# Load and store pacing on the sync queue, with a shorter load-ahead and matching reordering of Pool adds and Vector statistics

A Trainium2 kernel in raw Bass, reviewed for correctness before it was run.

## The reference

~~~python
import numpy as np
import jax
import jax.numpy as jnp
def _softmax(x, axis=-1):
    return jax.nn.softmax(x, axis=axis)
def _gelu(x):
    return jax.nn.gelu(x, approximate=True)
def _silu(x):
    return jax.nn.silu(x)
def _sigmoid(x):
    return jax.nn.sigmoid(x)
def _layernorm(x, axis=-1, eps=1e-05):
    m = jnp.mean(x, axis=axis, keepdims=True)
    v = jnp.var(x, axis=axis, keepdims=True)
    return (x - m) / jnp.sqrt(v + eps)
def _scatter_add(tgt, idx, src, axis=0):
    return tgt.at[idx].add(src)
def _segment_sum(src, seg, n):
    return jax.ops.segment_sum(src, seg, n)
kernel_name = 'mk_conv_preact_d1_conv_nchw256_r4_00f009'
def setup_inputs(seed: int=0):
    np.random.seed(seed)
    _w = jnp.asarray
    def _rec_inputs():
        import jax
        import jax.numpy as jnp
        _gk = jax.random.key(seed)
        x = -0.0002091 + 1 * jax.random.normal(jax.random.fold_in(_gk, 1), (32, 64, 56, 56), jnp.float32)
        return x
    x = _rec_inputs()
    def _L0_conv_setup():
        import jax, jax.numpy as jnp
        import numpy as np
        BOUND = 1.0
        key = jax.random.key(seed)
        kx, kw = jax.random.split(key)
        x = jax.random.normal(kx, (32, 64, 56, 56), dtype=jnp.float32)
        fan_in = 64 * 3 * 3
        fan_out = 64 * 3 * 3
        std = 2.0 * np.sqrt(2.0 / (fan_in + fan_out))
        W = jax.random.normal(kw, (64, 64, 3, 3), dtype=jnp.float32) * std
        return {'x': x, 'W': W}
    _L0_conv_all = _L0_conv_setup()
    _L0_conv_in = {k: v for k, v in _L0_conv_all.items() if k in ('W',)}
    del _L0_conv_all
    return {'x': x, 'L0_conv_W': _L0_conv_in['W']}
def reference(x, L0_conv_W):
    import jax
    import jax.numpy as jnp
    def _L0_conv_ref(x, W):
        import jax, jax.numpy as jnp
        import numpy as np
        BOUND = 1.0
        cw = jnp.clip(W, -BOUND, BOUND)
        bw = cw + jax.lax.stop_gradient(jnp.sign(W) - cw)
        out = jax.lax.conv_general_dilated(x, bw, window_strides=(1, 1), padding=((1, 1), (1, 1)), dimension_numbers=('NCHW', 'OIHW', 'NCHW'))
        return out
    def _gn(v, G=32, eps=1e-05):
        B_, C_, H_, W_ = v.shape
        g = v.reshape(B_, G, C_ // G, H_, W_)
        m = jnp.mean(g, axis=(2, 3, 4), keepdims=True)
        s = jnp.var(g, axis=(2, 3, 4), keepdims=True)
        return ((g - m) / jnp.sqrt(s + eps)).reshape(v.shape)
    def _ln_c(v, eps=1e-06):
        m = jnp.mean(v, axis=1, keepdims=True)
        s = jnp.var(v, axis=1, keepdims=True)
        return (v - m) / jnp.sqrt(s + eps)
    def _ln_t(v, eps=1e-05):
        m = jnp.mean(v, axis=-1, keepdims=True)
        s = jnp.var(v, axis=-1, keepdims=True)
        return (v - m) / jnp.sqrt(s + eps)
    def _to_tokens(v):
        B_, C_, H_, W_ = v.shape
        return v.reshape(B_, C_, H_ * W_).transpose(0, 2, 1)
    def _from_tokens(t, like):
        B_, C_, H_, W_ = like.shape
        return t.transpose(0, 2, 1).reshape(B_, C_, H_, W_)
    x = x + _L0_conv_ref(_gn(x), L0_conv_W)
    return x
_drawn_inputs = setup_inputs
def setup_inputs(seed=0):
    import zlib
    import numpy as np
    out = dict(_drawn_inputs(seed))
    spreads = {}
    factors = {}
    for name, (base, spread) in spreads.items():
        noise = np.random.default_rng([zlib.crc32(name.encode()), seed]).standard_normal(out[name].shape)
        drawn = base * np.exp(spread * noise) if base else spread * noise
        out[name] = jnp.asarray(drawn.astype(out[name].dtype))
    for name, factor in factors.items():
        out[name] = (out[name] * factor).astype(out[name].dtype)
    return out
~~~

## The kernel before

This version passed the check below.

~~~python
from contextlib import ExitStack
from dataclasses import dataclass
import concourse.bass as bass
from concourse import mybir
F32 = mybir.dt.float32
F16 = mybir.dt.float16
ALU = mybir.AluOpType
ACT = mybir.ActivationFunctionType
GROUPS = 32
EPS = 1e-5
SCALE = 2.0 ** 9
QUARTER = 0.25 / SCALE ** 2
XRING = 8
HRING = 3
NRING = 2
AHEAD = 4
WARM_UP = 17
KEEP_WARM = 4
WINOGRAD = (3, 6, 9, 12, 14)
LOW, HIGH, ALL = slice(0, 64), slice(64, 128), slice(0, 128)
@dataclass(frozen=True)
class Block:
    pair: int
    unit: int
    bank: int
    away: bool
    first: int
    rows: int
    product: int | None = None
    @property
    def halfway(self):
        return 9 if self.product is None else 3
def conv_preact_kernel(nc: bass.Bass, x: bass.AP, w: bass.AP, out: bass.AP):
    B, C, H, W = x.shape
    CO, _, KH, KW = w.shape
    assert 2 * C == 128 and CO == C and C // GROUPS == 2 and KH == KW == 3 and H == W == 56 and B % 2 == 0
    assert (C // GROUPS) * H * W * SCALE ** 2 < 65504.0 ** 2
    HW = H * W
    TAPS = KH * KW
    BR = 7
    BN = BR * W
    STAT = 448
    NSTAT = HW // STAT
    NP = B // 2
    LAST = NP - 1
    WROW, WROWS = 25, 18
    WPAIRS = WROWS // 2
    WN = WPAIRS * W
    def home_units(k):
        if k == LAST:
            return [[(0, 7), (14, 7)], [(28, 7), (42, 4)], [(50, 3)]]
        if k in WINOGRAD:
            return [[(WROW + WROWS, 7), (WROW + WROWS + 7, 6)], [2, 1], [0, 3]]
        return [[(0, 7), (14, 7)], [(28, 7), (42, 7)]]
    def away_units(k):
        if k == LAST:
            return [[(7, 7), (21, 7)], [(35, 7), (46, 4)], [(53, 3)]]
        if k in WINOGRAD:
            return [[(0, 8), (8, 8)], [(16, 9)]]
        return [[(7, 7), (21, 7)], [(35, 7), (49, 7)]]
    def home_before(k):
        return sum(len(home_units(i)) for i in range(k))
    def away_before(k):
        return sum(len(away_units(i)) for i in range(k))
    def home_blocks_before(k, i=0):
        return (sum(len(u) for j in range(k) for u in home_units(j))
                + sum(len(u) for u in home_units(k)[:i]) if k < NP else sum(len(u) for j in range(k) for u in home_units(j)))
    def away_blocks_before(k, i=0):
        return (sum(len(u) for j in range(k) for u in away_units(j))
                + sum(len(u) for u in away_units(k)[:i]) if k < NP else sum(len(u) for j in range(k) for u in away_units(j)))
    def blocks_of(k, away):
        out = []
        for i, unit in enumerate(away_units(k) if away else home_units(k)):
            u = (away_before(k) if away else home_before(k)) + i
            for j, what in enumerate(unit):
                bank = 2 * (u % 2) + j + (4 if away else 0)
                if isinstance(what, int):
                    out.append(Block(k, u, bank, away, WROW, WROWS, what))
                else:
                    out.append(Block(k, u, bank, away, *what))
        return out
    def by_scalar(k, i):
        return k != LAST and i == (0 if k in WINOGRAD else 1)
    AWAY = [(k, i) for k in range(NP) for i in range(len(away_units(k)))]
    def moves_before(u):
        return sum(by_scalar(*AWAY[v]) for v in range(u))
    def aways_before(u):
        return sum(0 if by_scalar(k, i) else len(away_units(k)[i]) if k == LAST and i else 1 for k, i in AWAY[:u])
    def winograd_before(k):
        return sum(p < k for p in WINOGRAD)
    def chunks(k):
        if k < 2:
            return [(0, 15), (15, 29), (29, 43), (43, 56)]
        if k in WINOGRAD:
            return [(0, 26), (42, 56)]
        return [(0, 29), (29, 56)]
    def chunks_before(k):
        return sum(len(chunks(i)) for i in range(k))
    def chunks_by(k, c):
        return chunks_before(k) + c
    PIECES = [(0, 16), (16, 32), (32, 48), (48, 56)]
    NPIECE = len(PIECES)
    with ExitStack() as ctx:
        def sb(name, shape, dt):
            return ctx.enter_context(nc.sbuf_tensor(name, shape, dt))
        def sem(name):
            return ctx.enter_context(nc.semaphore(name))
        xbuf = sb("xbuf", [128, XRING, HW], F32)
        xnorm = sb("xnorm", [128, NRING, HW], F32)
        halves = sb("halves", [128, HRING, 2, HW], F16)
        moved = sb("moved", [128, 2, 2 * 8 * W], F32)
        lines = sb("lines", [128, 4 * WN], F32)
        line_halves = sb("line_halves", [128, 2, 4 * WN], F16)
        lines_norm = sb("lines_norm", [128, 4 * WN], F32)
        w_products = sb("w_products", [128, 3, KW, CO], F16)
        w_outer = sb("w_outer", [128, KW, CO], F16)
        w_raw = sb("w_raw", [CO, C * TAPS], F32)
        w_sign = sb("w_sign", [CO, C * TAPS], F16)
        w_taps = sb("w_taps", [128, KH, KW, CO], F16)
        ident = sb("ident", [CO, CO], F16)
        filler = sb("filler", [128, 448], F16)
        stats = sb("stats", [128, 2 * NSTAT, 6], F32)
        own = sb("own", [128, 2], F32)
        var, std, inv, dev, eps, warm = [sb(name, [128, 1], F32)
                                         for name in ("var", "std", "inv", "dev", "eps", "warm")]
        coef = sb("coef", [128, XRING, 3], F32)
        psum = ctx.enter_context(nc.psum_tensor("psum", [128, 8, 512], F32))
        loaded = [[sem(f"loaded{s}_{p}") for p in range(NPIECE)] for s in range(XRING)]
        stored = [sem(f"stored{s}") for s in range(XRING)]
        w_loaded = sem("w_loaded")
        w_signed = sem("w_signed")
        ident_step = sem("ident_step")
        filler_ready = sem("filler_ready")
        eps_ready = sem("eps_ready")
        w_turned = sem("w_turned")
        w_ready = sem("w_ready")
        blocks_ready = sem("blocks_ready")
        coef_step = sem("coef_step")
        var_ready = sem("var_ready")
        std_ready = sem("std_ready")
        coef_ready = sem("coef_ready")
        xnorm_early = sem("xnorm_early")
        hi_early = sem("hi_early")
        lo_early = sem("lo_early")
        xnorm_ready = sem("xnorm_ready")
        hi_ready = sem("hi_ready")
        lo_ready = sem("lo_ready")
        lines_made = sem("lines_made")
        line_hi_ready = sem("line_hi_ready")
        line_lo_ready = sem("line_lo_ready")
        line_norm_ready = sem("line_norm_ready")
        outer_ready = sem("outer_ready")
        products_ready = sem("products_ready")
        product_added = sem("product_added")
        home_conv = sem("home_conv")
        away_conv = sem("away_conv")
        home_done = sem("home_done")
        away_done = sem("away_done")
        move_done = sem("move_done")
        add_done = sem("add_done")
        def at(t, a, b):
            return t[:, a * W:b * W]
        def both(t, k):
            return t[2 * k:2 * k + 2].rearrange("b c h w -> (b c) (h w)")
        block = ctx.enter_context(nc.Block())
        ORDER = sorted(range(TAPS), key=lambda t: (abs(t // KW - 1), abs(t % KW - 1)))
        TAP_ROWS = [1, 0, 2]
        DIFF, STEP, SUM = slice(0, 2 * WN), slice(2 * WN, 3 * WN), slice(3 * WN, 4 * WN)
        def landed(k):
            return 16 * (k // XRING + 1)
        def start_load(eng, k, n):
            a, b = PIECES[n]
            eng.dma_start(at(xbuf[:, k % XRING, :], a, b), at(both(x, k), a, b)).then_inc(loaded[k % XRING][n], 16)
        @block.sync
        def _(sp):
            for k in range(AHEAD):
                for n in range(NPIECE):
                    start_load(sp, k, n)
                if k == 0:
                    sp.dma_start(w_raw[:], w.rearrange("o c h w -> o (c h w)")).then_inc(w_loaded, 16)
            def store(k, a, b):
                sp.dma_start(at(both(out, k), a, b), at(xbuf[:, k % XRING, :], a, b)).then_inc(stored[k % XRING], 16)
            def wait_away(k, i):
                u = away_before(k) + i
                if by_scalar(k, i):
                    sp.wait_ge(add_done, moves_before(u + 1))
                else:
                    sp.wait_ge(away_done, 2 * aways_before(u + 1))
            def store_unit(k, i):
                if k in WINOGRAD:
                    if i == 0:
                        wait_away(k, 0)
                        store(k, 0, 16)
                        sp.wait_ge(home_done, home_before(k) + 1)
                        store(k, WROW + WROWS, H)
                    else:
                        wait_away(k, 1)
                        store(k, 16, WROW)
                        sp.wait_ge(home_done, home_before(k) + 3)
                        store(k, WROW, WROW + WROWS)
                    return
                sp.wait_ge(home_done, home_before(k) + i + 1)
                wait_away(k, i)
                store(k, 28 * i, 28 * i + 14)
                store(k, 28 * i + 14, 28 * i + 28)
            def load_ahead(k, n):
                new = k + AHEAD
                if new < NP:
                    if k in WINOGRAD:
                        sp.wait_ge(away_conv, away_blocks_before(k) + min(n, 3))
                    else:
                        sp.wait_ge(away_conv, away_blocks_before(k) + n)
                    start_load(sp, new, n - 1)
            for k in range(NP):
                if k >= 1:
                    store_unit(k - 1, 1)
                if XRING <= k + AHEAD < NP:
                    sp.wait_ge(stored[(k + AHEAD) % XRING], 64 * ((k + AHEAD) // XRING))
                load_ahead(k, 1)
                load_ahead(k, 2)
                store_unit(k, 0)
                load_ahead(k, 3)
                load_ahead(k, 4)
            for n, (first, rows) in enumerate(((28, 14), (42, 8), (50, 6))):
                sp.wait_ge(home_done, home_before(LAST) + 2 + n)
                sp.wait_ge(away_done, 2 * (aways_before(away_before(LAST) + 1) + 1 + n))
                store(LAST, first, first + rows)
            for k in range(NP - XRING, NP):
                sp.wait_ge(stored[k % XRING], 64 * (k // XRING + 1) + (16 if k == NP - 1 else 0))
        @block.gpsimd
        def _(pool):
            nc.gpsimd.memset(ident[:], 0.0).then_inc(ident_step, 1)
            pool.wait_ge(ident_step, 1)
            nc.gpsimd.affine_select(out=ident[:], in_=ident[:], compare_op=ALU.not_equal, fill=1.0,
                                    base=0, pattern=[[-1, CO]], channel_multiplier=1).then_inc(ident_step, 1)
            def lo(k, c):
                a, b = chunks(k)[c]
                pool.wait_ge(xnorm_ready, chunks_by(k, c))
                pool.wait_ge(hi_ready, chunks_by(k, c))
                nc.gpsimd.tensor_tensor(at(halves[:, k % HRING, 1, :], a, b), at(xnorm[:, k % NRING, :], a, b),
                                        at(halves[:, k % HRING, 0, :], a, b), ALU.subtract).then_inc(lo_ready, 1)
            def add_away(k, i):
                u = away_before(k) + i
                m = moves_before(u)
                pool.wait_ge(move_done, 2 * (m + 1))
                slot = xbuf[:, k % XRING, :]
                if k in WINOGRAD:
                    first = away_units(k)[i][0][0]
                    rows = sum(n for _, n in away_units(k)[i])
                    away, part = at(slot, first, first + rows), moved[:, m % 2, 0:rows * W]
                else:
                    away = at(slot, 28 * i, 28 * i + 28).rearrange("p (n m) -> p n m", m=2 * BN)[:, :, BN:]
                    part = moved[:, m % 2, 0:2 * BN].rearrange("p (n m) -> p n m", m=BN)
                nc.gpsimd.tensor_tensor(away, away, part, ALU.add).then_inc(add_done, 1)
            def make_lines(k):
                s = k % XRING
                for n in (1, 2):
                    pool.wait_ge(loaded[s][n], landed(k))
                if winograd_before(k):
                    pool.wait_ge(line_norm_ready, 2 * winograd_before(k))
                pairs_of_rows = at(xbuf[:, s, :], WROW, WROW + WROWS).rearrange("p (r m) -> p r m", m=2 * W)
                odd, even = pairs_of_rows[:, :, 0:W], pairs_of_rows[:, :, W:]
                nc.gpsimd.tensor_tensor(lines[:, STEP].rearrange("p (r w) -> p r w", w=W), even, odd,
                                        ALU.subtract).then_inc(lines_made, 1)
                nc.gpsimd.tensor_tensor(lines[:, DIFF], at(xbuf[:, s, :], WROW - 1, WROW + WROWS - 1),
                                        at(xbuf[:, s, :], WROW + 1, WROW + WROWS + 1), ALU.subtract).then_inc(lines_made, 1)
                nc.gpsimd.tensor_tensor(lines[:, SUM].rearrange("p (r w) -> p r w", w=W), odd, even,
                                        ALU.add).then_inc(lines_made, 1)
            def lo_lines(k):
                n = winograd_before(k)
                if n:
                    pool.wait_ge(home_conv, home_blocks_before(WINOGRAD[n - 1], 3))
                for i, some in enumerate((slice(0, 3 * WN), SUM)):
                    pool.wait_ge(line_hi_ready, 2 * n + i + 1)
                    pool.wait_ge(line_norm_ready, 2 * n + i + 1)
                    nc.gpsimd.tensor_tensor(line_halves[:, 1, some], lines_norm[:, some], line_halves[:, 0, some],
                                            ALU.subtract).then_inc(line_lo_ready, 1)
            def weights_of_products():
                pool.wait_ge(w_ready, KH)
                middle, above, below = (w_taps[:, n] for n in range(KH))
                nc.gpsimd.tensor_tensor(w_outer[:], above, below, ALU.add).then_inc(outer_ready, 1)
                nc.gpsimd.tensor_scalar(w_products[:, 2], below, -1.0, 0.0, ALU.mult, ALU.add).then_inc(products_ready, 1)
                pool.wait_ge(outer_ready, 1)
                nc.gpsimd.tensor_tensor(w_products[:, 0], w_outer[:], middle, ALU.add).then_inc(products_ready, 1)
                nc.gpsimd.tensor_tensor(w_products[:, 1], w_outer[:], middle, ALU.subtract).then_inc(products_ready, 1)
            for k in range(NP):
                if k >= 2 and k - 2 not in WINOGRAD:
                    add_away(k - 2, 1)
                for c in range(len(chunks(k))):
                    if (k, c) != (0, 0):
                        lo(k, c)
                if k == 0:
                    weights_of_products()
                if k + 1 in WINOGRAD:
                    make_lines(k + 1)
                if k in WINOGRAD:
                    lo_lines(k)
                if k - 1 in WINOGRAD:
                    add_away(k - 1, 0)
            if LAST - 1 not in WINOGRAD:
                add_away(LAST - 1, 1)
        @block.scalar
        def _(act):
            act.wait_ge(eps_ready, 1)
            nc.scalar.activation(warm[:], eps[:], ACT.Sqrt, bias=eps[:])
            act.wait_ge(w_loaded, 16)
            nc.scalar.sign(w_sign[:], w_raw[:]).then_inc(w_signed, 1)
            def deviation(k):
                act.wait_ge(var_ready, k + 1)
                nc.scalar.activation(std[:], own[:, 1:2], ACT.Sqrt, bias=eps[:], scale=QUARTER).then_inc(std_ready, 1)
            def normalise(k, c):
                a, b = chunks(k)[c]
                s = k % XRING
                nc.scalar.activation(at(xnorm[:, k % NRING, :], a, b), at(xbuf[:, s, :], a, b), ACT.Identity,
                                     bias=coef[:, s, 1:2], scale=coef[:, s, 0:1]).then_inc(xnorm_ready, 1)
            def hi(k, c):
                a, b = chunks(k)[c]
                s = k % XRING
                nc.scalar.activation(at(halves[:, k % HRING, 0, :], a, b), at(xbuf[:, s, :], a, b), ACT.Identity,
                                     bias=coef[:, s, 1:2], scale=coef[:, s, 0:1]).then_inc(hi_ready, 1)
            def move_away(k, i):
                u = away_before(k) + i
                m = moves_before(u)
                bank = 4 + 2 * (u % 2)
                act.wait_ge(away_conv, away_blocks_before(k, i + 1))
                if m >= 2:
                    act.wait_ge(add_done, m - 1)
                unit = away_units(k)[i]
                size = unit[0][1] * W
                for here, there in ((LOW, HIGH), (HIGH, LOW)):
                    nc.scalar.mul(moved[here, m % 2, 0:len(unit) * size].rearrange("p (n m) -> p n m", m=size),
                                  psum[there, bank:bank + len(unit), 0:size], 1.0 / SCALE).then_inc(move_done, 1)
            def line_upper(k):
                n = winograd_before(k)
                s = k % XRING
                act.wait_ge(lines_made, 3 * n + 2)
                if n:
                    act.wait_ge(home_conv, home_blocks_before(WINOGRAD[n - 1], 3))
                nc.scalar.activation(line_halves[:, 0, 0:3 * WN], lines[:, 0:3 * WN], ACT.Identity,
                                     scale=coef[:, s, 0:1]).then_inc(line_hi_ready, 1)
                if n:
                    act.wait_ge(line_lo_ready, 2 * n)
                nc.scalar.activation(lines_norm[:, 0:3 * WN], lines[:, 0:3 * WN], ACT.Identity,
                                     scale=coef[:, s, 0:1]).then_inc(line_norm_ready, 1)
                act.wait_ge(lines_made, 3 * n + 3)
                nc.scalar.activation(line_halves[:, 0, SUM], lines[:, SUM], ACT.Identity,
                                     bias=coef[:, s, 2:3], scale=coef[:, s, 0:1]).then_inc(line_hi_ready, 1)
                nc.scalar.activation(lines_norm[:, SUM], lines[:, SUM], ACT.Identity,
                                     bias=coef[:, s, 2:3], scale=coef[:, s, 0:1]).then_inc(line_norm_ready, 1)
            deviation(0)
            def w_copy(n):
                nc.scalar.copy(w_taps[:, n], psum[:, n, 0:KW * CO].rearrange("p (t o) -> p t o", o=CO)).then_inc(w_ready, 1)
            act.wait_ge(w_turned, 1)
            for n in range(KH):
                w_copy(n)
            for k in range(NP):
                if k >= 2 and k - 2 not in WINOGRAD:
                    move_away(k - 2, 1)
                act.wait_ge(coef_ready, 3 * (k + 1))
                if k >= HRING:
                    act.wait_ge(home_conv, home_blocks_before(k - HRING + 1))
                    act.wait_ge(away_conv, away_blocks_before(k - HRING + 1))
                if k >= NRING:
                    act.wait_ge(lo_ready, chunks_before(k - NRING + 1) - 1)
                for c in range(len(chunks(k))):
                    if (k, c) != (0, 0):
                        hi(k, c)
                        normalise(k, c)
                if k in WINOGRAD:
                    line_upper(k)
                if k + 1 < NP:
                    deviation(k + 1)
                if k - 1 in WINOGRAD:
                    move_away(k - 1, 0)
            if LAST - 1 not in WINOGRAD:
                move_away(LAST - 1, 1)
        @block.vector
        def _(dve):
            nc.vector.memset(eps[:], EPS * QUARTER).then_inc(eps_ready, 1)
            nc.vector.memset(filler[:], 1.0).then_inc(filler_ready, 1)
            def pair_stats(k, some):
                s = k % XRING
                for n in some:
                    if n % 2 == 0:
                        dve.wait_ge(loaded[s][n // 2], landed(k))
                    nc.vector.bn_stats(stats[:, n, :], xbuf[:, s, n * STAT:(n + 1) * STAT]).then_inc(blocks_ready, 1)
            def aggregate(k):
                dve.wait_ge(blocks_ready, NSTAT * (k + 1))
                nc.vector.stream_shuffle(stats[:, NSTAT:2 * NSTAT, :], stats[:, 0:NSTAT, :],
                                         [i ^ 1 for i in range(32)]).then_inc(coef_step, 1)
                dve.wait_ge(coef_step, 4 * k + 1)
                nc.vector.bn_aggr(own[:], stats[:]).then_inc(var_ready, 1)
                dve.wait_ge(var_ready, k + 1)
                nc.vector.tensor_scalar(var[:], own[:, 1:2], QUARTER, EPS * QUARTER,
                                        ALU.mult, ALU.add).then_inc(coef_step, 1)
            def scale(k):
                s = k % XRING
                dve.wait_ge(std_ready, k + 1)
                nc.vector.reciprocal(inv[:], std[:]).then_inc(coef_step, 1)
                dve.wait_ge(coef_step, 4 * k + 3)
                nc.vector.tensor_scalar(dev[:], var[:], inv[:], std[:], ALU.mult, ALU.add).then_inc(coef_step, 1)
                dve.wait_ge(coef_step, 4 * k + 4)
                nc.vector.reciprocal(coef[:, s, 0:1], dev[:]).then_inc(coef_ready, 1)
                dve.wait_ge(coef_ready, 3 * k + 1)
                nc.vector.tensor_scalar(coef[:, s, 1:2], own[:, 0:1], -1.0, coef[:, s, 0:1],
                                        ALU.mult, ALU.mult).then_inc(coef_ready, 1)
                nc.vector.tensor_scalar(coef[:, s, 2:3], own[:, 0:1], -2.0, coef[:, s, 0:1],
                                        ALU.mult, ALU.mult).then_inc(coef_ready, 1)
            def early_chunk():
                a, b = chunks(0)[0]
                dve.wait_ge(coef_ready, 2)
                nc.vector.tensor_scalar(at(halves[:, 0, 0, :], a, b), at(xbuf[:, 0, :], a, b),
                                        coef[:, 0, 0:1], coef[:, 0, 1:2], ALU.mult, ALU.add).then_inc(hi_early, 1)
                nc.vector.tensor_scalar(at(xnorm[:, 0, :], a, b), at(xbuf[:, 0, :], a, b),
                                        coef[:, 0, 0:1], coef[:, 0, 1:2], ALU.mult, ALU.add).then_inc(xnorm_early, 1)
                dve.wait_ge(hi_early, 1)
                dve.wait_ge(xnorm_early, 1)
                nc.vector.tensor_tensor(at(halves[:, 0, 1, :], a, b), at(xnorm[:, 0, :], a, b),
                                        at(halves[:, 0, 0, :], a, b), ALU.subtract).then_inc(lo_early, 1)
            def add_rows(k, bank, first, rows):
                part = at(xbuf[:, k % XRING, :], first, first + rows)
                return nc.vector.scalar_tensor_tensor(part, psum[:, bank, 0:rows * W], 1.0 / SCALE, part, ALU.mult, ALU.add)
            def add_home(k, i):
                u = home_before(k) + i
                bank = 2 * (u % 2)
                dve.wait_ge(home_conv, home_blocks_before(k, i + 1))
                if k in WINOGRAD:
                    (first, rows), (second, fewer) = home_units(k)[i]
                    add_rows(k, bank, first, rows)
                    add_rows(k, bank + 1, second, fewer).then_inc(home_done, 1)
                    return
                both_rows = at(xbuf[:, k % XRING, :], 28 * i, 28 * i + 28).rearrange("p (n m) -> p n m", m=2 * BN)[:, :, 0:BN]
                nc.vector.scalar_tensor_tensor(both_rows, psum[:, bank:bank + 2, 0:BN], 1.0 / SCALE, both_rows,
                                               ALU.mult, ALU.add).then_inc(home_done, 1)
            def add_away(k, i):
                u = away_before(k) + i
                bank = 4 + 2 * (u % 2)
                dve.wait_ge(away_conv, away_blocks_before(k, i + 1))
                if k in WINOGRAD:
                    first, rows = away_units(k)[i][0]
                    part, made = at(xbuf[:, k % XRING, :], first, first + rows), psum[:, bank, 0:rows * W]
                else:
                    part = at(xbuf[:, k % XRING, :], 28 * i, 28 * i + 28).rearrange("p (n m) -> p n m", m=2 * BN)[:, :, BN:]
                    made = psum[:, bank:bank + 2, 0:BN]
                for here, there in ((LOW, HIGH), (HIGH, LOW)):
                    nc.vector.scalar_tensor_tensor(part[here], made[there], 1.0 / SCALE,
                                                   part[here], ALU.mult, ALU.add).then_inc(away_done, 1)
            def add_last(n, home, away):
                dve.wait_ge(home_conv, home_blocks_before(LAST, 1) + n + 1)
                add_rows(LAST, home.bank, home.first, home.rows).then_inc(home_done, 1)
                dve.wait_ge(away_conv, away_blocks_before(LAST, 1) + n + 1)
                part = at(xbuf[:, LAST % XRING, :], away.first, away.first + away.rows)
                for here, there in ((LOW, HIGH), (HIGH, LOW)):
                    nc.vector.scalar_tensor_tensor(part[here], psum[there, away.bank, 0:away.rows * W], 1.0 / SCALE,
                                                   part[here], ALU.mult, ALU.add).then_inc(away_done, 1)
            def add_product(k, row, bank, factor):
                part = at(xbuf[:, k % XRING, :], WROW, WROW + WROWS).rearrange("p (r m) -> p r m", m=2 * W)[:, :, row * W:(row + 1) * W]
                made = psum[:, bank, 0:WN].rearrange("p (r w) -> p r w", w=W)
                return nc.vector.scalar_tensor_tensor(part, made, factor / SCALE, part, ALU.mult, ALU.add)
            def add_inner(k):
                bank = 2 * ((home_before(k) + 1) % 2)
                n = winograd_before(k)
                dve.wait_ge(home_conv, home_blocks_before(k, 1) + 1)
                add_product(k, 0, bank, 0.5).then_inc(product_added, 1)
                add_product(k, 1, bank, -0.5).then_inc(product_added, 1)
                dve.wait_ge(home_conv, home_blocks_before(k, 1) + 2)
                dve.wait_ge(product_added, 3 * n + 1)
                add_product(k, 0, bank + 1, 0.5).then_inc(product_added, 1)
                dve.wait_ge(product_added, 3 * n + 2)
                add_product(k, 1, bank + 1, 0.5).then_inc(home_done, 1)
            def add_outer(k):
                bank = 2 * ((home_before(k) + 2) % 2)
                dve.wait_ge(home_conv, home_blocks_before(k, 3))
                dve.wait_ge(product_added, 3 * (winograd_before(k) + 1))
                add_product(k, 0, bank, 1.0)
                dve.wait_ge(home_done, home_before(k) + 2)
                add_product(k, 1, bank + 1, 1.0).then_inc(home_done, 1)
            for k in range(2):
                pair_stats(k, range(NSTAT))
                aggregate(k)
                scale(k)
                if k == 0:
                    early_chunk()
            for k in range(NP):
                if 1 <= k < NP - 1:
                    scale(k + 1)
                if k >= 1 and k - 1 not in WINOGRAD:
                    add_home(k - 1, 1)
                if k - 1 in WINOGRAD:
                    add_outer(k - 1)
                    add_away(k - 1, 1)
                if 1 <= k < NP - 2:
                    pair_stats(k + 2, range(NSTAT))
                add_home(k, 0)
                if k not in WINOGRAD:
                    add_away(k, 0)
                if k == 0:
                    pair_stats(2, range(NSTAT))
                if k < NP - 2:
                    aggregate(k + 2)
                if k in WINOGRAD:
                    add_inner(k)
            for n, (home, away) in enumerate(zip(blocks_of(LAST, False)[2:], blocks_of(LAST, True)[2:])):
                add_last(n, home, away)
        @block.tensor
        def _(pe):
            def warm(rounds):
                for _ in range(rounds):
                    for n, (lanes, cols) in enumerate(((LOW, LOW), (HIGH, HIGH), (LOW, HIGH), (HIGH, LOW))):
                        pe.matmul(psum[cols, 3 + 4 * (n // 2), 0:448], filler[lanes, 0:CO], filler[lanes, :],
                                  start=True, stop=True)
            pe.wait_ge(loaded[0][0], 16)
            pe.wait_ge(filler_ready, 1)
            warm(WARM_UP)
            pe.wait_ge(ident_step, 2)
            pe.wait_ge(w_signed, 1)
            turned = w_sign[:].rearrange("o (c t) -> o t c", t=TAPS)
            for n, ky in enumerate(TAP_ROWS):
                for kx in range(KW):
                    for lanes in (LOW, HIGH):
                        mm = pe.matmul(psum[lanes, n, kx * CO:(kx + 1) * CO],
                                       turned[:, ky * KW + kx, :], ident[:], start=True, stop=True)
            mm.then_inc(w_turned, 1)
            warm(KEEP_WARM)
            def wait_bank(b):
                if b.unit < 2:
                    return
                if not b.away:
                    pe.wait_ge(home_done, b.unit - 1)
                elif by_scalar(*AWAY[b.unit - 2]):
                    pe.wait_ge(move_done, 2 * moves_before(b.unit - 1))
                else:
                    pe.wait_ge(away_done, 2 * aways_before(b.unit - 1))
            def last_chunk(b):
                k = b.pair
                return next(n for n, (a, z) in enumerate(chunks(k)) if min(b.first + b.rows, H - 1) < z)
            def wait_upper(b):
                k = b.pair
                if b.product is None:
                    if (k, last_chunk(b)) == (0, 0):
                        pe.wait_ge(hi_early, 1)
                    else:
                        pe.wait_ge(hi_ready, chunks_by(k, last_chunk(b)))
                else:
                    pe.wait_ge(products_ready, 3)
                    pe.wait_ge(line_hi_ready, 2 * winograd_before(k) + (2 if b.product == 1 else 1))
            def wait_lower(b):
                k = b.pair
                if b.product is not None:
                    pe.wait_ge(line_lo_ready, 2 * winograd_before(k) + (2 if b.product == 1 else 1))
                elif (k, last_chunk(b)) == (0, 0):
                    pe.wait_ge(lo_early, 1)
                else:
                    pe.wait_ge(lo_ready, chunks_by(k, last_chunk(b)))
            def step(b, n):
                half, m = divmod(n, b.halfway)
                if n == 0:
                    wait_bank(b)
                    wait_upper(b)
                    if b == blocks_of(0, False)[0]:
                        pe.wait_ge(w_ready, 1)
                if (n, b) == (KW, blocks_of(0, False)[0]):
                    pe.wait_ge(w_ready, KH)
                if n == b.halfway:
                    wait_lower(b)
                first_step, last_step = n == 0, n == 2 * b.halfway - 1
                for lanes, cols in ((LOW, HIGH), (HIGH, LOW)) if b.away else ((LOW, LOW), (HIGH, HIGH)):
                    if b.product is None:
                        t = ORDER[m]
                        dy, dx = t // KW - 1, t % KW - 1
                        r0, r1 = max(b.first, -dy), min(b.first + b.rows, H - dy)
                        outs = psum[cols, b.bank, (r0 - b.first) * W:(r1 - b.first) * W].rearrange("p (h w) -> p h w", w=W)
                        ins = at(halves[lanes, b.pair % HRING, half, :], r0 + dy, r1 + dy).rearrange("p (h w) -> p h w", w=W)
                        weights = w_taps[lanes, TAP_ROWS.index(dy + 1), dx + 1, :]
                    else:
                        dx = (0, -1, 1)[m]
                        outs = psum[cols, b.bank, 0:WN].rearrange("p (h w) -> p h w", w=W)
                        if b.product in (0, 3):
                            both_rows = line_halves[lanes, half, DIFF].rearrange("p (h m) -> p h m", m=2 * W)
                            ins = both_rows[:, :, 0:W] if b.product == 0 else both_rows[:, :, W:]
                        else:
                            ins = line_halves[lanes, half, STEP if b.product == 2 else SUM].rearrange("p (h w) -> p h w", w=W)
                        if b.product == 0:
                            weights = w_taps[lanes, TAP_ROWS.index(0), dx + 1, :]
                        else:
                            weights = w_products[lanes, b.product - 1, dx + 1, :]
                    left, right = max(0, -dx), min(W, W - dx)
                    mm = pe.matmul(outs[:, :, left:right], weights, ins[:, :, left + dx:right + dx],
                                   start=first_step, stop=last_step)
                if last_step:
                    mm.then_inc(away_conv if b.away else home_conv, 1)
            def columns(b):
                return b.rows * W if b.product is None else WN
            for k in range(NP):
                home, away = blocks_of(k, False), blocks_of(k, True)
                home_time = away_time = 0
                h = a = home_step = away_step = 0
                if k == 0:
                    for half in range(2):
                        for here, there in zip(home[:2], away[:2]):
                            for n in range(half * TAPS, (half + 1) * TAPS):
                                step(here, n)
                                step(there, n)
                    h = a = 2
                while h < len(home) or a < len(away):
                    if h < len(home) and (a == len(away) or home_time <= away_time):
                        step(home[h], home_step)
                        home_time += columns(home[h])
                        h, home_step = (h, home_step + 1) if home_step + 1 < 2 * home[h].halfway else (h + 1, 0)
                    else:
                        step(away[a], away_step)
                        away_time += columns(away[a])
                        a, away_step = (a, away_step + 1) if away_step + 1 < 2 * away[a].halfway else (a + 1, 0)
_INS = ["x", "L0_conv_W"]
def kernel(**inputs):
    import numpy as _np
    import concourse.bacc as _bacc
    from concourse import mybir as _mybir
    from concourse.bass_utils import run_bass_kernel_spmd as _run
    nc = _bacc.Bacc("TRN2", target_bir_lowering=False, num_devices=1)
    arrays, args = {}, []
    for name in _INS:
        a = _np.ascontiguousarray(inputs[name])
        arrays[f"in_{name}_dram"] = a
        args.append(nc.dram_tensor(f"in_{name}_dram", a.shape, _mybir.dt.from_np(a.dtype), kind="ExternalInput").ap())
    shape = tuple(inputs["x"].shape)
    args.append(nc.dram_tensor("out_0_dram", shape, _mybir.dt.float32, kind="ExternalOutput").ap())
    conv_preact_kernel(nc, *args)
    r = _run(nc, [arrays], core_ids=[0])
    return r.results[0]["out_0_dram"]
~~~

## The change

The sync engine now keeps only about three transfers in flight. Every load from pair 1 on and every store but the last three is appended to a list `ended`, and a new transfer issued by `load` or `paced_store` first waits for the one three places back. Loads run three pairs ahead instead of four, are issued two pieces at a time, and alternate with the stores. The Winograd pairs store in four differently cut pieces. On Pool, the away add moves behind the lower halves of a Winograd pair, and on Vector the statistics of pair 3 are split around the adds of pair 1, so that each engine does first what the next one needs.

~~~diff
--- before.py
+++ after.py
@@ -12,9 +12,9 @@
 QUARTER = 0.25 / SCALE ** 2
 XRING = 8
 HRING = 3
 NRING = 2
-AHEAD = 4
+AHEAD = 3
 WARM_UP = 17
 KEEP_WARM = 4
 WINOGRAD = (3, 6, 9, 12, 14)
 LOW, HIGH, ALL = slice(0, 64), slice(64, 128), slice(0, 128)
@@ -172,56 +172,67 @@
             a, b = PIECES[n]
             eng.dma_start(at(xbuf[:, k % XRING, :], a, b), at(both(x, k), a, b)).then_inc(loaded[k % XRING][n], 16)
         @block.sync
         def _(sp):
-            for k in range(AHEAD):
-                for n in range(NPIECE):
-                    start_load(sp, k, n)
-                if k == 0:
-                    sp.dma_start(w_raw[:], w.rearrange("o c h w -> o (c h w)")).then_inc(w_loaded, 16)
+            for n in range(NPIECE):
+                start_load(sp, 0, n)
+            sp.dma_start(w_raw[:], w.rearrange("o c h w -> o (c h w)")).then_inc(w_loaded, 16)
+            for n in range(NPIECE):
+                start_load(sp, 1, n)
+            ended = [(loaded[1][n], 16) for n in range(NPIECE)]
+            def load(k, n):
+                sp.wait_ge(*ended[-3])
+                start_load(sp, k, n)
+                ended.append((loaded[k % XRING][n], landed(k)))
             def store(k, a, b):
                 sp.dma_start(at(both(out, k), a, b), at(xbuf[:, k % XRING, :], a, b)).then_inc(stored[k % XRING], 16)
             def wait_away(k, i):
                 u = away_before(k) + i
                 if by_scalar(k, i):
                     sp.wait_ge(add_done, moves_before(u + 1))
                 else:
                     sp.wait_ge(away_done, 2 * aways_before(u + 1))
+            stores = [0] * XRING
+            def paced_store(k, a, b):
+                sp.wait_ge(*ended[-3])
+                store(k, a, b)
+                stores[k % XRING] += 16
+                ended.append((stored[k % XRING], stores[k % XRING]))
             def store_unit(k, i):
                 if k in WINOGRAD:
                     if i == 0:
-                        wait_away(k, 0)
-                        store(k, 0, 16)
                         sp.wait_ge(home_done, home_before(k) + 1)
-                        store(k, WROW + WROWS, H)
-                    else:
-                        wait_away(k, 1)
-                        store(k, 16, WROW)
-                        sp.wait_ge(home_done, home_before(k) + 3)
-                        store(k, WROW, WROW + WROWS)
+                        paced_store(k, WROW + WROWS, H)
+                        return
+                    wait_away(k, 0)
+                    paced_store(k, 0, 16)
+                    sp.wait_ge(home_done, home_before(k) + 3)
+                    wait_away(k, 1)
+                    paced_store(k, 16, WROW + 9)
+                    paced_store(k, WROW + 9, WROW + WROWS)
                     return
                 sp.wait_ge(home_done, home_before(k) + i + 1)
                 wait_away(k, i)
-                store(k, 28 * i, 28 * i + 14)
-                store(k, 28 * i + 14, 28 * i + 28)
-            def load_ahead(k, n):
+                paced_store(k, 28 * i, 28 * i + 14)
+                paced_store(k, 28 * i + 14, 28 * i + 28)
+            for n in range(NPIECE):
+                load(2, n)
+            for k in range(NP):
                 new = k + AHEAD
                 if new < NP:
-                    if k in WINOGRAD:
-                        sp.wait_ge(away_conv, away_blocks_before(k) + min(n, 3))
-                    else:
-                        sp.wait_ge(away_conv, away_blocks_before(k) + n)
-                    start_load(sp, new, n - 1)
-            for k in range(NP):
+                    if new >= XRING:
+                        sp.wait_ge(stored[new % XRING], 64 * (new // XRING))
+                    if k:
+                        sp.wait_ge(away_conv, away_blocks_before(k))
+                    load(new, 0)
+                    load(new, 1)
                 if k >= 1:
                     store_unit(k - 1, 1)
-                if XRING <= k + AHEAD < NP:
-                    sp.wait_ge(stored[(k + AHEAD) % XRING], 64 * ((k + AHEAD) // XRING))
-                load_ahead(k, 1)
-                load_ahead(k, 2)
+                if new < NP:
+                    sp.wait_ge(away_conv, away_blocks_before(k) + 2)
+                    load(new, 2)
+                    load(new, 3)
                 store_unit(k, 0)
-                load_ahead(k, 3)
-                load_ahead(k, 4)
             for n, (first, rows) in enumerate(((28, 14), (42, 8), (50, 6))):
                 sp.wait_ge(home_done, home_before(LAST) + 2 + n)
                 sp.wait_ge(away_done, 2 * (aways_before(away_before(LAST) + 1) + 1 + n))
                 store(LAST, first, first + rows)
@@ -283,13 +294,15 @@
                 pool.wait_ge(outer_ready, 1)
                 nc.gpsimd.tensor_tensor(w_products[:, 0], w_outer[:], middle, ALU.add).then_inc(products_ready, 1)
                 nc.gpsimd.tensor_tensor(w_products[:, 1], w_outer[:], middle, ALU.subtract).then_inc(products_ready, 1)
             for k in range(NP):
-                if k >= 2 and k - 2 not in WINOGRAD:
+                if k >= 2 and k - 2 not in WINOGRAD and k not in WINOGRAD:
                     add_away(k - 2, 1)
                 for c in range(len(chunks(k))):
                     if (k, c) != (0, 0):
                         lo(k, c)
+                if k >= 2 and k - 2 not in WINOGRAD and k in WINOGRAD:
+                    add_away(k - 2, 1)
                 if k == 0:
                     weights_of_products()
                 if k + 1 in WINOGRAD:
                     make_lines(k + 1)
@@ -488,13 +501,17 @@
                     add_home(k - 1, 1)
                 if k - 1 in WINOGRAD:
                     add_outer(k - 1)
                     add_away(k - 1, 1)
-                if 1 <= k < NP - 2:
+                if k == 1:
+                    pair_stats(3, range(4))
+                elif 1 <= k < NP - 2:
                     pair_stats(k + 2, range(NSTAT))
                 add_home(k, 0)
                 if k not in WINOGRAD:
                     add_away(k, 0)
+                if k == 1:
+                    pair_stats(3, range(4, NSTAT))
                 if k == 0:
                     pair_stats(2, range(NSTAT))
                 if k < NP - 2:
                     aggregate(k + 2)
~~~

## The check

The check is the build for the chip, then a run in the instruction-level simulator with its race detector on. The run must end, and the outputs must be finite and agree with the reference within bounds. The ways it can end:

A. it passes
B. a data race: two accesses to the same memory (SBUF, PSUM or DRAM) that nothing orders, a PSUM bank conflict among them
C. a semaphore race: a wait that different increments can meet, or an increment or clear that is not ordered with a wait and can change what the wait sees
D. deadlock or hang: instructions wait on each other for ever, whether the build finds the cycle, the simulator stops, or the run times out
E. NaN or inf turns up in an output or on the way
F. wrong values: finite, but they differ from the reference by more than the check allows
G. a read of memory that was never written or still holds another tile's data, or an access out of bounds
H. the build refuses the kernel: no space, an operand or instruction that the hardware rules do not allow, or a check of the builder such as low-precision accumulation
I. the chip stops the program with an error

## The review, before the run

**Pacing waits on `stored` (least trusted).** `paced_store` appends `(stored[k % XRING], stores[k % XRING])`, and a later `sp.wait_ge(*ended[-3])` waits for that running total. All four stores of a pair increment the same semaphore.

Trace the start:
- After k = 0 the list ends L3.2, L3.3, A, B. A is rows 0–14 of pair 0 with target 16. B is rows 14–28 with target 32. Both increment `stored[0]`.
- At k = 1, `load(4, 0)` waits for L3.3.
- `load(4, 1)` then waits for A, that is `stored[0] >= 16`. B was issued two transfers earlier and nothing has waited for it.
- A and B may be in flight together. B's 16, or a mixture of partial counts, can satisfy a wait meant for A.

The DMA page of the Trainium skill says that completion is not FIFO per issuing engine, and that two DMAs in flight need separate semaphores for such a wait. The shape recurs at `load(4, 3)`, which waits for `stored[0] >= 48` with the store for 64 outstanding, and in most later pairs.

No data depends on this wait, because it only throttles. The numbers would therefore be right, but the wait itself is ambiguous. The earlier version waited on `stored` only at full totals (64 per pair, 80 for the last). Its loads used one semaphore per piece, `loaded[s][p]`, and the new load waits stay unambiguous for that reason.

**Totals on `stored`.** An ordinary pair has 2 + 2 stores, a Winograd pair 1 + 3, and the last pair 2 + 3. That gives 64, 64 and 80, which matches `64 * (new // XRING)` and the final `+ 16`. Safe.

**Reuse of `xbuf`.** For `new >= 8` the full total of pair `new - 8` is awaited before `load(new, 0)`. Readers of the old pair precede its adds, and the adds precede its stores. Safe.

**Winograd store ranges.**
- Rows 43–56 follow `home_before(k) + 1`, which is `add_home(k, 0)`.
- Rows 0–16 follow Pool's add through `wait_away(k, 0)`.
- Rows 16–34 and 34–43 follow both `home_done` at +3 (`add_inner` and `add_outer`) and `wait_away(k, 1)`.

Coverage is complete with no overlap.

**Deadlock with `AHEAD = 3`.** Vector trip j needs L(j+2), which sync issues in trip j−1 behind `store_unit(j-2, 1)`.
- For an ordinary pair that store needs Vector's `add_home(j-2, 1)` in trip j−1 and Pool's `add_away(j-2, 1)` in trip j.
- When j is a Winograd pair the Pool add now follows `lo(j, c)`. That needs ScalarE trip j, whose coefficients come from `scale(j)` in Vector trip j−1, so there is no cycle.
- After a Winograd pair, `add_outer`, `add_away(.., 1)` and Pool's `add_away(.., 0)` all happen before the dependent statistics.
- `make_lines(6)` in Pool trip 5 needs L6.2 from sync trip 3, which needs `add_away(2, 1)` in Pool trip 4. That also closes.

**`moved` ring.** The move order and the add order are both (0,1), (1,1), (2,1), (3,0), (4,1) and so on. `act.wait_ge(add_done, m - 1)` still protects the two slots. Safe.

**Statistics.** Pair 3 gets blocks 0–3 and then 4–6, which is seven in all. `aggregate(3)` waits for `blocks_ready` at 28, after both parts. The `stats` rows are free because `aggregate(2)` waited on `var_ready`. The first part needs only L3.0 and L3.1, which wait on no compute. Safe.

**PSUM, shapes, dtypes and numerics.** PE, bank waits, tile shapes and arithmetic are untouched. No allocation or semaphore was added.

The remaining doubt is whether the detector treats transfers of one queue as ordered. If it does, nothing else found here would fail.

Chances: A 0.27, B 0.03, C 0.62, D 0.04, E 0.005, F 0.01, G 0.01, H 0.01, I 0.005.
Forecast: C

## The result

The version failed with a semaphore race.

~~~text
SemaphoreRace: SP (I-88) waits for semaphore $132 stored0 >= 16, which can be met by SP (I-81) (incremented it to 16) and also by SP (I-83) (incremented it to 32): on hardware the wait may pass after either.
~~~

## The repair

A later version passed the same check. Against the failing version:

~~~diff
--- before.py
+++ after.py
@@ -126,7 +126,7 @@
         coef = sb("coef", [128, XRING, 3], F32)
         psum = ctx.enter_context(nc.psum_tensor("psum", [128, 8, 512], F32))
         loaded = [[sem(f"loaded{s}_{p}") for p in range(NPIECE)] for s in range(XRING)]
-        stored = [sem(f"stored{s}") for s in range(XRING)]
+        stored = [[sem(f"stored{s}_{n}") for n in range(5)] for s in range(XRING)]
         w_loaded = sem("w_loaded")
         w_signed = sem("w_signed")
         ident_step = sem("ident_step")
@@ -183,44 +183,43 @@
                 sp.wait_ge(*ended[-3])
                 start_load(sp, k, n)
                 ended.append((loaded[k % XRING][n], landed(k)))
-            def store(k, a, b):
-                sp.dma_start(at(both(out, k), a, b), at(xbuf[:, k % XRING, :], a, b)).then_inc(stored[k % XRING], 16)
+            def store(k, n, a, b):
+                sp.dma_start(at(both(out, k), a, b), at(xbuf[:, k % XRING, :], a, b)).then_inc(stored[k % XRING][n], 16)
             def wait_away(k, i):
                 u = away_before(k) + i
                 if by_scalar(k, i):
                     sp.wait_ge(add_done, moves_before(u + 1))
                 else:
                     sp.wait_ge(away_done, 2 * aways_before(u + 1))
-            stores = [0] * XRING
-            def paced_store(k, a, b):
+            def paced_store(k, n, a, b):
                 sp.wait_ge(*ended[-3])
-                store(k, a, b)
-                stores[k % XRING] += 16
-                ended.append((stored[k % XRING], stores[k % XRING]))
+                store(k, n, a, b)
+                ended.append((stored[k % XRING][n], landed(k)))
             def store_unit(k, i):
                 if k in WINOGRAD:
                     if i == 0:
                         sp.wait_ge(home_done, home_before(k) + 1)
-                        paced_store(k, WROW + WROWS, H)
+                        paced_store(k, 0, WROW + WROWS, H)
                         return
                     wait_away(k, 0)
-                    paced_store(k, 0, 16)
+                    paced_store(k, 1, 0, 16)
                     sp.wait_ge(home_done, home_before(k) + 3)
                     wait_away(k, 1)
-                    paced_store(k, 16, WROW + 9)
-                    paced_store(k, WROW + 9, WROW + WROWS)
+                    paced_store(k, 2, 16, WROW + 9)
+                    paced_store(k, 3, WROW + 9, WROW + WROWS)
                     return
                 sp.wait_ge(home_done, home_before(k) + i + 1)
                 wait_away(k, i)
-                paced_store(k, 28 * i, 28 * i + 14)
-                paced_store(k, 28 * i + 14, 28 * i + 28)
+                paced_store(k, 2 * i, 28 * i, 28 * i + 14)
+                paced_store(k, 2 * i + 1, 28 * i + 14, 28 * i + 28)
             for n in range(NPIECE):
                 load(2, n)
             for k in range(NP):
                 new = k + AHEAD
                 if new < NP:
                     if new >= XRING:
-                        sp.wait_ge(stored[new % XRING], 64 * (new // XRING))
+                        for n in range(4):
+                            sp.wait_ge(stored[new % XRING][n], landed(new - XRING))
                     if k:
                         sp.wait_ge(away_conv, away_blocks_before(k))
                     load(new, 0)
@@ -235,9 +234,11 @@
             for n, (first, rows) in enumerate(((28, 14), (42, 8), (50, 6))):
                 sp.wait_ge(home_done, home_before(LAST) + 2 + n)
                 sp.wait_ge(away_done, 2 * (aways_before(away_before(LAST) + 1) + 1 + n))
-                store(LAST, first, first + rows)
+                store(LAST, 2 + n, first, first + rows)
             for k in range(NP - XRING, NP):
-                sp.wait_ge(stored[k % XRING], 64 * (k // XRING + 1) + (16 if k == NP - 1 else 0))
+                for n in range(4):
+                    sp.wait_ge(stored[k % XRING][n], landed(k))
+            sp.wait_ge(stored[LAST % XRING][4], 16)
         @block.gpsimd
         def _(pool):
             nc.gpsimd.memset(ident[:], 0.0).then_inc(ident_step, 1)
~~~

## Why

**The fault.** The pacing list `ended` records each paced store as a running total on a semaphore that all stores of a pair share:

`ended.append((stored[k % XRING], stores[k % XRING]))`

The paced transfer three places later waits for such an entry through `sp.wait_ge(*ended[-3])`. A running total can be met by another store when a later store on the same semaphore has been issued by the time of the wait and nothing orders it behind the earlier ones.

**The order of events on sync.**
- In trip k = 0, `load(3, 0)` to `load(3, 3)` are appended. Then `store_unit(0, 0)` issues store A (rows 0–14, target 16) and store B (rows 14–28, target 32), both on `stored[0]`.
- B waited for L3.2, not for A, so the two may be in flight together.
- In trip k = 1, `load(4, 0)` sees the list end in L3.3, A, B and waits for L3.3.
- `load(4, 1)` sees A, B, L4.0 and waits for A, that is `stored[0] >= 16`.

Each entry is waited for at most once, because the list grows by one per paced transfer. The value 16 on `stored[0]` occurs once, since `stores` never goes back. So `load(4, 1)` holds the only wait of that form, and it is the reported one. The two increments in the message are then A (to 16) and B (to 32). B is already issued and unawaited, and A and B are not ordered, so either may bring the count to 16.

The same shape returns after this point:
- `load(4, 3)` waits for `stored[0] >= 48` with the store that takes it to 64 issued.
- After Winograd pair 3, `load(7, 2)` waits for 32 and `load(7, 3)` for 48, with later stores of pair 3 issued.

The message names only the one wait, so these are counted from the code and were not seen in a run.

The wait for 32 by the first store of `store_unit(0, 1)` is sound, because only A and B have been issued by then. Waits for full totals, such as `64 * (new // XRING)`, are sound for the same reason.

**The repair.** `stored = [[sem(f"stored{s}_{n}") for n in range(5)] for s in range(XRING)]` gives each store of a slot its own semaphore. `paced_store` appends `(stored[k % XRING][n], landed(k))`. A store by the pair eight later reuses a semaphore only after the loop before `load(new, 0)` has waited for the old value. At most one store per `stored` semaphore is then in flight, and each wait on one has one increment that can meet it.

This cures the fault: the wait now means the store it was written for, and the pacing is kept.

The other changed lines follow from the split. These include the index arguments in `store_unit`, `store(LAST, 2 + n, ...)`, the four-way reuse wait, and the final waits. The last pair has five stores, hence `sp.wait_ge(stored[LAST % XRING][4], 16)`.

**What the repair left alone.** `AHEAD = 3`, the three-back pacing, the new Winograd store cuts, the moved Pool add and the split statistics of pair 3 all stay in the passing version. The load entries were sound throughout, because each piece has its own semaphore.

The evidence does not settle whether the pacing makes the kernel faster.

## On a chip

The wait could also pass early on the chip: the Trainium skill's DMA page reports, observed on trn2 in one test program, that when two transfers in flight share a semaphore the later one's early engine completions can fill the earlier one's count. By the code, the harm would be looser pacing and not wrong data, because reuse of `xbuf` and the end of the program wait for full totals on `stored`; no chip run is shown.

## The review in hindsight

The forecast was right. The deciding step was to write out the list as "L3.3, A, B" and follow it to `load(4, 1)`, where "`stored[0] >= 16`" is awaited while B is issued and unawaited. The tool names exactly that semaphore, that value and the increments to 16 and 32.

The review also separated partial totals from full ones, which is why it did not suspect the reuse waits, and it observed that the load entries were safe through `loaded[s][p]`. The repair copies that pattern for the stores.

The remaining doubt, "whether the detector treats transfers of one queue as ordered", carried 0.27 for a pass. The DMA page it had already cited says that completion is not FIFO per issuing engine. The result shows that the checker does not rely on such an order for this wait either.

The claim that the shape recurs "in most later pairs" was worked out only for `load(4, 3)`. The list after Winograd pair 3 does bear it out there, with waits for 32 and 48 by the loads of pair 7.

## What to carry to other kernels

When a change starts to wait on a DMA semaphore at a running total, list the transfers already issued on that semaphore at that wait. If their total exceeds the awaited value and no earlier wait orders the later ones behind it, a later one can help to meet it, even when all come from one queue. Check too whether a wait is for the full total of everything issued on its semaphore, as the reuse and final waits here are; to wait for one transfer among several in flight, give each in-flight transfer its own semaphore. Check waits that only throttle too, since the race check rejected this one although no data hangs on it.
